# A change to a kernel

A Trainium2 kernel in raw Bass. Each change is traced through the code before it is run; then its result is given, and at the end why.

## The inputs

From the reference program:

~~~python
kernel_name = 'mk_lm_tower_d1_tok_ids512_r4_09cfe0'
~~~

The reference program's inputs, by name, type and shape:

~~~text
x: int32 [16, 256]
L0_tok_W: float32 [128, 50257]
L0_tok_b: float32 [128]
L0_attn_omega: float32 [128]
L0_attn_log_gamma: float32 [128]
L0_attn_dt: float32 []
L0_attn_W_psi: float32 [256, 128]
L0_attn_b_psi: float32 [256]
L0_attn_W_phi: float32 [256, 128]
L0_attn_b_phi: float32 [256]
L0_attn_W_bs: float32 [128, 128]
L0_attn_b_bs: float32 [128]
L0_attn_W_btx: float32 [128, 128]
L0_attn_b_btx: float32 [128]
L0_attn_W_bth: float32 [128, 256]
L0_attn_b_bth: float32 [128]
L0_attn_w_gate: float32 [1, 128]
L0_attn_b_gate: float32 [1]
L0_attn_tau: float32 [1]
L0_attn_beta: float32 [1]
L0_attn_mimo_w: float32 [16, 8, 8]
L0_attn_band_idx: int32 [4, 32]
L0_ffn_Ws: float32 [128, 8]
L0_ffn_bs: float32 [8]
L0_ffn_W1: float32 [8, 128, 512]
L0_ffn_b1: float32 [8, 512]
L0_ffn_W2: float32 [8, 512, 128]
L0_ffn_b2: float32 [8, 128]
~~~

## The kernel

This version passes the check below. Parts that the changes do not touch are left out, as marked.

~~~python
from contextlib import ExitStack
import numpy as np
import concourse.bass as bass
from concourse import mybir
ALU = mybir.AluOpType
ACT = mybir.ActivationFunctionType
AX = mybir.AxisListType
F32 = mybir.dt.float32
I32 = mybir.dt.int32
P = 128
BATCH, SEQ, D = 16, 256, 128
T = BATCH * SEQ
TILES = T // P
GT = 4
GN = GT * P
GB = GN // SEQ
G = T // GN
BANDS = 4
BW = D // BANDS
E = 8
F = 512
FC = F // P
REGION = T + P
DUMMY = E * REGION
SLOTS = TILES + E
RC = D + 4
LN_EPS = 1e-5
NORM_EPS2 = 1e-24
TWO_PI = 2.0 * np.pi
PI_A = 6.28125
PI_B = float(np.float32(TWO_PI - PI_A))
PI_C = float(TWO_PI - PI_A - PI_B)
ROUND = 12582912.0
W_PSI, W_PHI, W_BS, W_BTX, W_BTH, W_GATE, W_MIMO, W_PHIN = 0, 2, 4, 5, 6, 8, 9, 10
NW = 12
(C_BPSI, C_BPHI, C_BBS, C_BBTX, C_BBTH, C_OMEGA, C_LGAM, C_DT, C_BGATE, C_TAU, C_BETA) = (0, 2, 4, 5, 6, 7, 8, 9, 10, 11, 12)
NC = 13
K_ADT, K_NR, K_R, K_NBG, K_BT, K_TINV, K_BETA, K_RL, K_T = range(9)
def lm_tower(nc, ids, emb, emb_b, wcat, vecs, band, gate_ws, gate_bs, w1, b1, w2, b2, out):
    sorted_rows = nc.dram_tensor("sorted_rows", [DUMMY + P, RC], F32, kind="Internal").ap()
    out_rows = out.rearrange("b l d -> (b l) d")
    with ExitStack() as ctx:
        def sb(name, shape, dt=F32):
            return ctx.enter_context(nc.sbuf_tensor(name, shape, dt))
        def sem(name):
            return ctx.enter_context(nc.semaphore(name))
        bank = [ctx.enter_context(nc.psum_tensor(f"bank{i}", [P, 512], F32)) for i in range(8)]
        idx = sb("idx", [P, TILES], I32)
        embb = sb("embb", [P, D])
        W = sb("W", [P, NW, P])
# ... lines 51 to 54 left out
        gbs = sb("gbs", [P, E])
        w1s = sb("w1s", [P, E, F])
        w2s = sb("w2s", [P, E, FC * D])
        b1s = sb("b1s", [P, E, F])
        b2s = sb("b2s", [P, E, D])
        kv = sb("kv", [P, 9])
        ident = sb("ident", [P, P])
        upper = sb("upper", [P, P])
        ones = sb("ones", [P, P])
        iota_p = sb("iota_p", [P, 1])
        iota_t = sb("iota_t", [P, SEQ])
        tab = sb("tab", [P, 3, SEQ])
        decay = sb("decay", [P, 2 * GB, SEQ])
        selz = sb("selz", [P, 3, 3 * BANDS])
        sel5 = sb("sel5", [P, BANDS + 1])
        selT = sb("selT", [3 * BANDS, 2, P])
        mimoC = sb("mimoC", [3 * BANDS, P])
        wq = sb("wq", [P, 2, BANDS + 1])
        bq = sb("bq", [P, 2, BANDS])
        bphib = sb("bphib", [P, 2, P])
        tokid = sb("tokid", [P, TILES])
        expb = sb("expb", [P, E])
        eights = sb("eights", [P, E])
        padrow = sb("padrow", [P, RC])
        rows_buf = sb("rows_buf", [P, SLOTS * RC])
        feat = rows_buf[:, 0:TILES * D].rearrange("p (a b) -> p a b", b=D)
        xr = rows_buf[:, :].rearrange("p (a b) -> p a b", b=RC)
# ... lines 82 to 85 left out
        xn = sb("xn", [P, GT, D])
        xT = sb("xT", [P, 4, GN])
        rot = sb("rot", [P, 4, GN])
        ang = rot[:, 0, :].rearrange("p (a t) -> p a t", a=2)
        psi = sb("psi", [P, 2, 2, GN])
        gate = sb("gate", [P, 2, GN])
        sp_a = sb("sp_a", [P, 2, GN])
        sp_m = sb("sp_m", [P, 2, GN])
        sp_l = sb("sp_l", [P, 2, GN])
        ga = sb("ga", [P, GN])
        wg = sb("wg", [P, GN])
        u = sb("u", [P, 2, GN])
        g_s = sb("g_s", [P, 2, GN])
        hprev = sb("hprev", [P, 2 * GB, SEQ + 1])
        hpad = sb("hpad", [P, 2 * GB, SEQ + 2])
        fir = sb("fir", [P, 2, GN])
        rnd = fir[:, :, 0:SEQ]
        H = sb("H", [P, 3, 2, GN])
        hsq = sb("hsq", [P, 2, GN])
        xp = sb("xp", [P, 4, GN])
        NSTAT = 10
        st = sb("st", [P, GT, NSTAT, BANDS + 1])
        bt_ = sb("bnd_t", [P, 20, GT, 2, BANDS])
        t12 = sb("t12", [P, GT, 3 * BANDS])
        t12T = sb("t12T", [3 * BANDS, GN])
        e4 = sb("e4", [P, 2, GT, BANDS])
        lns = sb("lns", [P, 2, GT])
        uu = sb("uu", [P, 2, GN])
        row = sb("row", [P, 2, GT, RC])
        hf = sb("hf", [P, GT, D])
        bnd = sb("bnd", [P, GT, 6])
        mvd = sb("mvd", [P, GT, 2])
        ds_ = sb("ds_", [P, 4, GT])
        x2 = sb("x2", [P, GT, D])
        x2T = sb("x2T", [P, GN])
        lg = sb("lg", [P, GT, E])
        lt = sb("lt", [P, 4, GT, E])
        ex = sb("ex", [P, GT, E])
        oh = sb("oh", [P, GT, E])
        lm = sb("lm", [P, 4, GT])
        pos = sb("pos", [P, 3, GT, E])
        posi = sb("posi", [P, 2, GT], I32)
        base = sb("base", [P, 2, E])
        mp = sb("mp", [P, 8, E])
        mcmp = fir[:, 0, 0:E * TILES].rearrange("p (a b) -> p a b", b=TILES)
        mcmp2 = fir[:, 1, 0:SLOTS * E].rearrange("p (a b) -> p a b", b=E)
        mt = sb("mt", [P, 7, SLOTS])
        iota_s = sb("iota_s", [P, SLOTS])
# ... lines 134 to 136 left out
                           for r in range(2) for c in (0, 2 * P))
        tick = sb("tick", [P, 1])
        yid = sb("yid", [P, 2, 1], I32)
        names = (
            "idx_in embb_in setup_in weights_in gathered0 gathered1 "
            "pads_made consts_made angles_made lgam_exp decay_log tables_made sel_made sel_turned setup_made "
            "z_stats z_factors xn_made xn_turned xT_made "
            "psi_proj psi_read gate_proj gate_exp gate_made bs_proj bs_read sp1_made w1_made hprev_made "
            "bth_proj bth_read sp2_made w2_made H_made hsq_made phi_proj prod_made "
            "stats_sum stats_copied logits4 exps4 sum4 lnsum4 log4 soft4 t12_made t12_turned t12_copied spread uu_made mixed "
            "h2_stats x2_made x2_turned x2T_made router_logits logits_read shifted8 exps8 onehot_made "
            "ranks_made pos_made scattered0 scattered1 "
            "plan_made padded rows_in0 rows_in1 rows_in2 rows_in3 rows_in4 rows_in5 rows_in6 rows_in7 "
            "y2_made y2_turned y2T_made hidden hidden_b hidden_g hidden_turned hT_made y_sum y_made "
            "put0 put1 put_ticks y_steps rows_ready "
            "pool_steps act_steps dve_steps f_act_steps").split()
        S = {n: sem(n) for n in names}
        class Steps:
            def __init__(self, eng, name):
                self.eng, self.sem, self.n = eng, S[name], 0
            def go(self, ins):
                self.n += 1
                ins.then_inc(self.sem, 1)
            def wait(self):
                self.eng.wait_ge(self.sem, self.n)
            def __call__(self, ins):
                self.go(ins)
                self.wait()
        def wait(eng, name, n):
            if n > 0:
                eng.wait_ge(S[name], min(n, G))
        def bc(ap, axis, shape):
            return ap.unsqueeze(axis).broadcast_to(shape)
        def rsqrt(step, eng, y, v, t):
            step(eng.tensor_scalar(y.bitcast(I32), v.bitcast(I32), -0.5, 1597463007.0, ALU.mult, ALU.add))
            for _ in range(3):
                step(eng.tensor_tensor(t, y, y, ALU.mult))
                step(eng.tensor_tensor(t, t, v, ALU.mult))
                step(eng.tensor_scalar(t, t, -0.5, 1.5, ALU.mult, ALU.add))
                step(eng.tensor_tensor(y, y, t, ALU.mult))
        def tiles(buf, g):
            return buf[:, g * GT:(g + 1) * GT]
        def at(buf, i):
            if isinstance(i, int):
                return buf[:, i, :]
            return buf[:, bass.ds(i, 1), :].rearrange("p a b -> p (a b)")
        def expert(eng, t):
            return eng.value_load(plan[0:1, t:t + 1] if isinstance(t, int) else plan[0:1, bass.ds(t, 1)],
                                  min_val=0, max_val=E - 1)
        def pipeline(eng, stages):
            first, last = 6, SLOTS - 2
            def slot(t, k, whole):
                for lead, stage in stages:
                    if whole or 0 <= t + k + lead < SLOTS:
                        stage(t + k + lead, (k + lead) % 2)
# ... lines 192 to 224 left out
            def load(t, k):
                r = sp.value_load(plan[0:1, bass.ds(SLOTS + t, 1)], min_val=0, max_val=DUMMY)
                sp.dma_start(at(xr, t), sorted_rows[bass.ds(r, P), :]).then_inc(S[f"rows_in{k}"], 16)
# ... lines 228 to 240 left out
        def _(pool):
# ... lines 242 to 244 left out
            def gather(g):
                for t in range(g * GT, (g + 1) * GT):
                    pool.indirect_dma_start(
                        out=feat[:, t, :], out_offset=None, in_=emb,
                        in_offset=bass.IndirectOffsetOnAxis(ap=idx[:, t:t + 1], axis=0),
                    ).then_inc(S[f"gathered{g % 2}"], 16)
            gather(0)
            step(pool.memset(padrow[:, :], 0.0))
            pool.memset(padrow[:, D + 3:D + 4], float(T)).then_inc(S["pads_made"], 1)
            kw = dict(allow_small_or_imprecise_dtypes=True)
            step(pool.memset(ones[:, :], 1.0))
            step(pool.memset(ident[:, :], 0.0))
            step(pool.memset(upper[:, :], 1.0))
            step(pool.affine_select(out=ident[:, :], in_=ident[:, :], compare_op=ALU.not_equal, fill=1.0,
                                    base=0, pattern=[[-1, P]], channel_multiplier=1))
            step(pool.affine_select(out=upper[:, :], in_=upper[:, :], compare_op=ALU.is_gt, fill=0.0,
                                    base=0, pattern=[[1, P]], channel_multiplier=-1))
            step(pool.iota(iota_p[:, :], pattern=[[0, 1]], base=0, channel_multiplier=1, **kw))
            step(pool.iota(iota_t[:, :], pattern=[[1, SEQ]], base=0, channel_multiplier=0, **kw))
            step(pool.iota(iota_s[:, :], pattern=[[1, SLOTS]], base=0, channel_multiplier=0, **kw))
            step(pool.iota(tokid[:, :], pattern=[[P, TILES]], base=0, channel_multiplier=1, **kw))
            step(pool.iota(expb[:, :], pattern=[[REGION, E]], base=0, channel_multiplier=0, **kw))
            step(pool.iota(eights[:, :], pattern=[[-1, E]], base=E, channel_multiplier=0, **kw))
            step(pool.memset(hprev[:, :, :], 0.0))
            step(pool.memset(hpad[:, :, :], 0.0))
            step(pool.memset(selz[:, :, :], 0.0))
            step(pool.memset(sel5[:, :], 1.0))
            step(pool.memset(decay[:, :, :], 1.0))
            step(pool.memset(decay[:, :, 0:1], 0.0))
            pool.memset(base[:, 0, :], 0.0).then_inc(S["consts_made"], 1)
            gather(1)
            def z_factors(g):
                p = g % 2
                pool.wait_ge(S["z_stats"], g + 1)
                if g >= 2:
                    pool.wait_ge(S["xn_made"], g - 1)
# ... lines 281 to 292 left out
            B = lambda k: bt_[:, k, :, :, :]
# ... lines 294 to 297 left out
            def bands_a(g):
                pool.wait_ge(S["stats_copied"], g + 1)
                if g == 0:
                    pool.wait_ge(S["setup_made"], 1)
                s1, s2, x12, x34, q = (st[:, :, 2 * k:2 * k + 2, 0:BANDS] for k in range(5))
                v, t2 = v2(1), v2(3)
                step(ts(m, st[:, :, 0:2, BANDS], 1.0 / D, 0.0, ALU.mult, ALU.add))
                step(ts(v, st[:, :, 2:4, BANDS], 1.0 / D, 0.0, ALU.mult, ALU.add))
                step(tt(t2, m, m, ALU.mult))
                step(tt(v, v, t2, ALU.subtract))
# ... lines 308 to 310 left out
                Q = B(5)
# ... lines 312 to 343 left out
                tt(e4[:, 0, :, :], ab, mx[:, :, 2:3].broadcast_to([P, GT, BANDS]), ALU.subtract)\
                    .then_inc(S["logits4"], 1)
            def bands_b(g):
                pool.wait_ge(S["exps4"], g + 1)
                ex4, sm, ck, fn, mf = e4[:, 1, :, :], v4(18), v4(13), B(12), B(10)
                step(tt(sm[:, :, 0:2], ex4[:, :, 0:2], ex4[:, :, 2:4], ALU.add))
                tt(lns[:, 0, :], sm[:, :, 0], sm[:, :, 1], ALU.add).then_inc(S["sum4"], 1)
                pool.wait_ge(S["lnsum4"], g + 1)
                tt(e4[:, 0, :, :], e4[:, 0, :, :], bc(lns[:, 1, :], 2, [P, GT, BANDS]), ALU.subtract)\
                    .then_inc(S["log4"], 1)
                pool.wait_ge(S["soft4"], g + 1)
                step(ts(ck, ex4, float(BANDS) / BW, None, ALU.mult))
                step(tt(fn, al, bc(ck, 2, full), ALU.mult))
# ... lines 357 to 360 left out
                if g >= 1:
                    pool.wait_ge(S["t12_turned"], g)
                step(ts(t12[:, :, 0:BANDS], fn[:, :, 0, :], 1.0, 0.0, ALU.mult, ALU.add))
                step(ts(t12[:, :, BANDS:2 * BANDS], fn[:, :, 1, :], -1.0, 0.0, ALU.mult, ALU.add))
                tt(t12[:, :, 2 * BANDS:], mf[:, :, 1, :], mf[:, :, 0, :], ALU.subtract).then_inc(S["t12_made"], 1)
            def scatter(g):
                p = g % 2
                pool.wait_ge(S["pos_made"], g + 1)
                for j in range(GT):
                    pool.indirect_dma_start(
                        out=sorted_rows, out_offset=bass.IndirectOffsetOnAxis(ap=posi[:, p, j:j + 1], axis=0),
                        in_=row[:, p, j, :], in_offset=None,
                    ).then_inc(S[f"scattered{p}"], 16)
            def next_gather(g):
                pool.wait_ge(S[f"gathered{g % 2}"], 16 * GT * (g // 2))
                gather(g)
# ... lines 377 to 392 left out
            def put(t, k):
                if not (isinstance(t, int) and t == 0):
                    pool.wait_ge(S["put_ticks"], t)
                pool.wait_ge(S["y_made"], t + 1)
                tt(tick[:, :], ones[:, 0:1], ones[:, 0:1], ALU.mult).then_inc(S["put_ticks"], 1)
                pool.indirect_dma_start(
                    out=out_rows, out_offset=bass.IndirectOffsetOnAxis(ap=yid[:, k, :], axis=0),
                    in_=yo[:, k, :], in_offset=None, bounds_check=T - 1, oob_is_err=False,
                ).then_inc(S[f"put{k}"], 16)
            for k in range(2):
# ... lines 403 to 407 left out
        def _(act):
            A = act.activation
# ... lines 410 to 414 left out
            act.wait_ge(S["angles_made"], 1)
            A(tab[:, 0:2, :], ang[:, :, :], ACT.Sin).then_inc(S["tables_made"], 1)
            A(tab[:, 2, :], ang[:, 0, :], ACT.Sin).then_inc(S["tables_made"], 1)
            def xT_copy(g):
                act.wait_ge(S["xn_turned"], g + 1)
                wait(act, "stats_sum", g - 3)
                A(xT[:, g % 4, :], bank[6][:, :], ACT.Copy).then_inc(S["xT_made"], 1)
            def gate_exp(g):
                act.wait_ge(S["gate_proj"], g + 1)
                if g == 0:
                    act.wait_ge(S["setup_made"], 1)
                A(ga[:, :], bank[2][:, :], ACT.Exp, bias=kv[:, K_NBG:K_NBG + 1], scale=-1.0)\
                    .then_inc(S["gate_exp"], 1)
            def gate_rest(g):
                p = g % 2
                act.wait_ge(S["gate_exp"], g + 1)
                if g >= 2:
                    act.wait_ge(S["w2_made"], g - 1)
                step(A(gate[:, p, :], ga[:, :], ACT.Ln, bias=1.0))
                A(gate[:, p, :], gate[:, p, :], ACT.Exp, scale=-1.0).then_inc(S["gate_made"], 1)
            def softplus(g, k, proj, read, used, done, x, bias):
                act.wait_ge(S[proj], g + 1)
                if g >= 1:
                    act.wait_ge(S[used], g)
                step.go(A(sp_m[:, k, :], x[:, :], ACT.Relu, bias=bias))
                A(sp_a[:, k, :], x[:, :], ACT.Abs, bias=bias).then_inc(S[read], 1)
                act.wait_ge(S[read], g + 1)
                step(A(sp_a[:, k, :], sp_a[:, k, :], ACT.Exp, scale=-1.0))
                A(sp_l[:, k, :], sp_a[:, k, :], ACT.Ln, bias=1.0).then_inc(S[done], 1)
            def exps4(g):
                act.wait_ge(S["logits4"], g + 1)
                A(e4[:, 1, :, :], e4[:, 0, :, :], ACT.Exp).then_inc(S["exps4"], 1)
                act.wait_ge(S["sum4"], g + 1)
                A(lns[:, 1, :], lns[:, 0, :], ACT.Ln).then_inc(S["lnsum4"], 1)
                act.wait_ge(S["log4"], g + 1)
                A(e4[:, 1, :, :], e4[:, 0, :, :], ACT.Exp).then_inc(S["soft4"], 1)
            xT_copy(0)
            xT_copy(1)
            for i in range(G + 5):
                if 0 <= i - 3 < G:
                    act.wait_ge(S["t12_turned"], i - 2)
                    wait(act, "mixed", i - 3)
                    A(t12T[:, :], bank[7][0:3 * BANDS, :], ACT.Copy).then_inc(S["t12_copied"], 1)
                if 0 <= i - 1 < G:
                    softplus(i - 1, 1, "bth_proj", "bth_read", "w2_made", "sp2_made", bank[6], kv[:, K_BT:K_BT + 1])
                if 0 <= i < G:
                    gate_exp(i)
                if 0 <= i - 4 < G:
                    act.wait_ge(S["shifted8"], i - 3)
                    A(ex[:, :, :], lt[:, 0, :, :], ACT.Exp).then_inc(S["exps8"], 1)
                if 0 <= i < G:
                    gate_rest(i)
                    softplus(i, 0, "bs_proj", "bs_read", "w1_made", "sp1_made", bank[3], vec[:, C_BBS:C_BBS + 1])
                if 0 <= i - 2 < G:
                    exps4(i - 2)
                if 0 <= i - 1 < G:
                    g = i - 1
                    act.wait_ge(S["H_made"], g + 1)
                    wait(act, "stats_sum", g)
                    A(hsq[:, :, :], H[:, g % 3, :, :], ACT.Square).then_inc(S["hsq_made"], 1)
                if 0 <= i - 3 < G:
                    g = i - 3
                    act.wait_ge(S["x2_turned"], g + 1)
                    wait(act, "router_logits", g)
                    A(x2T[:, :], bank[3][:, :], ACT.Copy).then_inc(S["x2T_made"], 1)
                if 0 <= i - 1 < G:
                    g = i - 1
                    act.wait_ge(S["stats_sum"], g + 1)
                    wait(act, "logits4", g)
                    A(st[:, :, :, :].rearrange("p a b c -> p (a b c)"),
                      bank[7][:, 0:GT * NSTAT * (BANDS + 1)], ACT.Copy).then_inc(S["stats_copied"], 1)
                if i + 2 < G:
                    xT_copy(i + 2)
            def gelu(t, k):
                act.wait_ge(S["hidden_b"], t + 1)
                if not (isinstance(t, int) and t < 2):
                    act.wait_ge(S["hidden_turned"], t - 1)
                A(hg[:, k, :], hb[:, k, :], ACT.Gelu).then_inc(S["hidden_g"], 1)
            def hT_copy(t, k):
                act.wait_ge(S["hidden_turned"], t + 1)
                if not (isinstance(t, int) and t < 2):
                    act.wait_ge(S["y_sum"], t - 1)
                A(hT[:, k, :], bank[4 + k][:, :], ACT.Copy).then_inc(S["hT_made"], 1)
            pipeline(act, ((0, gelu), (-2, hT_copy)))
        @block.tensor
        def _(pe):
            mm = pe.matmul
            pe.wait_ge(S["sel_made"], 1)
            pe.wait_ge(S["setup_in"], 80)
            for s in range(2):
                pe.transpose(bank[0][0:3 * BANDS, s * P:(s + 1) * P], selz[:, s, :], ident[:, :])
            mm(bank[1][0:3 * BANDS, 0:P], selz[:, 2, :], W[:, W_MIMO, :], start=True, stop=True)
            for r in range(2):
                mm(bank[2][:, r * 5:r * 5 + 5], W[:, W_PHIN + r, :], sel5[:, :], start=True, stop=True)
            for r in range(2):
                last = mm(bank[3][:, r * 4:r * 4 + 4], bphib[:, r, :], sel5[:, 0:BANDS], start=True, stop=True)
            last.then_inc(S["sel_turned"], 1)
            def turn(dst, src, done):
                for j in range(GT):
                    last = pe.transpose(dst[:, j * P:(j + 1) * P], src[:, j, :], ident[:, :])
                last.then_inc(S[done], 1)
            def z_turn(g):
                pe.wait_ge(S["xn_made"], g + 1)
                wait(pe, "xT_made", g)
                wait(pe, "bth_read", g - 2)
                turn(bank[6], xn, "xn_turned")
            def psi_project(g):
                pe.wait_ge(S["xT_made"], g + 1)
                wait(pe, "psi_read", g)
                for r in range(2):
                    last = mm(bank[r][:, :], W[:, W_PSI + r, :], xT[:, g % 4, :], start=True, stop=True)
                last.then_inc(S["psi_proj"], 1)
# ... lines 527 to 530 left out
            for i in range(G + 5):
                if 0 <= i - 3 < G:
                    pe.wait_ge(S["t12_made"], i - 2)
                    wait(pe, "stats_copied", i - 1)
                    wait(pe, "pos_made", i - 4)
                    for j in range(GT):
                        last = pe.transpose(bank[7][0:3 * BANDS, j * P:(j + 1) * P], t12[:, j, :], ident[:, :])
                    last.then_inc(S["t12_turned"], 1)
                if 0 <= i - 1 < G:
                    g = i - 1
                    pe.wait_ge(S["hprev_made"], g + 1)
                    wait(pe, "xT_made", i + 2)
                    mm(bank[6][:, :], W[:, W_BTX, :], xT[:, g % 4, :], start=True, stop=False)
                    for r in range(2):
                        last = mm(bank[6][:, :], W[:, W_BTH + r, :], hprev[:, r * GB:(r + 1) * GB, 0:SEQ],
                                  start=False, stop=(r == 1))
                    last.then_inc(S["bth_proj"], 1)
                if 0 <= i - 3 < G:
                    pe.wait_ge(S["t12_copied"], i - 2)
                    wait(pe, "prod_made", i - 1)
                    for r in range(2):
                        last = mm(bank[4 + r][:, :], selT[:, r, :], t12T[:, :], start=True, stop=True)
                    last.then_inc(S["spread"], 1)
                if 0 <= i - 4 < G:
                    g = i - 4
                    pe.wait_ge(S["x2T_made"], g + 1)
                    wait(pe, "t12_copied", i - 2)
                    wait(pe, "stats_copied", i - 1)
                    wait(pe, "pos_made", g)
                    for j in range(GT):
                        last = mm(bank[7][:, j * E:(j + 1) * E], x2T[:, j * P:(j + 1) * P], gws[:, :],
                                  start=True, stop=True)
                    last.then_inc(S["router_logits"], 1)
                if 0 <= i < G:
                    x = xT[:, i % 4, :]
                    wait(pe, "h2_stats", i - 3)
                    mm(bank[2][:, :], W[:, W_GATE, :], x, start=True, stop=True).then_inc(S["gate_proj"], 1)
                    wait(pe, "x2T_made", i - 3)
                    mm(bank[3][:, :], W[:, W_BS, :], x, start=True, stop=True).then_inc(S["bs_proj"], 1)
                if 0 <= i - 4 < G:
                    pe.wait_ge(S["onehot_made"], i - 3)
                    for j in range(GT + 1):
                        o = bank[7][:, j * E:(j + 1) * E]
                        for s in range(j):
                            last = mm(o, ones[:, :], oh[:, s, :], start=(s == 0), stop=(s == j - 1 and j == GT))
                        if j < GT:
                            last = mm(o, upper[:, :], oh[:, j, :], start=(j == 0), stop=True)
                    last.then_inc(S["ranks_made"], 1)
                if 0 <= i - 3 < G:
                    g = i - 3
                    pe.wait_ge(S["uu_made"], g + 1)
                    wait(pe, "gate_exp", i + 1)
                    wait(pe, "h2_stats", g)
                    for j in range(GT):
                        c = slice(j * P, (j + 1) * P)
                        for r in range(2):
                            mm(bank[2][:, c], uu[:, r, c], W[:, W_MIMO, :], start=(r == 0), stop=False)
                        last = mm(bank[2][:, c], t12T[:, c], mimoC[:, :], start=False, stop=True)
                    last.then_inc(S["mixed"], 1)
                if 0 <= i - 1 < G:
                    g = i - 1
                    wait(pe, "prod_made", g)
                    wait(pe, "uu_made", i - 2)
                    for r in range(2):
                        last = mm(bank[4 + r][:, :], W[:, W_PHI + r, :], xT[:, g % 4, :], start=True, stop=True)
                    last.then_inc(S["phi_proj"], 1)
                if i + 1 < G:
                    psi_project(i + 1)
                if 0 <= i - 1 < G:
                    g = i - 1
                    pe.wait_ge(S["hsq_made"], g + 1)
                    pe.wait_ge(S["prod_made"], g + 1)
                    wait(pe, "stats_copied", g)
                    wait(pe, "t12_copied", i - 2)
                    wait(pe, "pos_made", i - 3)
                    for j in range(GT):
                        c = slice(j * P, (j + 1) * P)
                        srcs = [H[:, g % 3, 0, c], H[:, g % 3, 1, c], hsq[:, 0, c], hsq[:, 1, c]]
                        srcs += [xp[:, k, c] for k in range(4)] + [xT[:, g % 4, c]] * 2
                        for k, s in enumerate(srcs):
                            o = (j * NSTAT + k) * (BANDS + 1)
                            rhs = sel5[:, :] if k < 8 else wq[:, k - 8, :]
                            last = mm(bank[7][:, o:o + BANDS + 1], s, rhs, start=True, stop=True)
                    last.then_inc(S["stats_sum"], 1)
                if 0 <= i - 3 < G:
                    pe.wait_ge(S["x2_made"], i - 2)
                    wait(pe, "bs_read", i + 1)
                    wait(pe, "x2T_made", i - 3)
                    turn(bank[3], x2, "x2_turned")
                if i + 2 < G:
                    z_turn(i + 2)
            pe.wait_ge(S["weights_in"], 64)
            pe.wait_ge(S["plan_made"], 1)
            def x_turn(t, k):
                pe.wait_ge(S["y2_made"], t + 1)
                if not (isinstance(t, int) and t < 2):
                    pe.wait_ge(S["y2T_made"], t - 1)
                pe.transpose(bank[k][:, 0:P], y2[:, k, :], ident[:, :]).then_inc(S["y2_turned"], 1)
            def up(t, k):
                pe.wait_ge(S["y2T_made"], t + 1)
                if not (isinstance(t, int) and t < 2):
                    pe.wait_ge(S["hidden_b"], t - 1)
                e = expert(pe, t)
                mm(bank[2 + k][:, :], y2T[:, k, :], at(w1s, e), start=True, stop=True).then_inc(S["hidden"], 1)
            def h_turn(t, k):
                pe.wait_ge(S["hidden_g"], t + 1)
                if not (isinstance(t, int) and t < 2):
                    pe.wait_ge(S["hT_made"], t - 1)
                for c in range(FC):
                    last = pe.transpose(bank[4 + k][:, c * P:(c + 1) * P], hg[:, k, c * P:(c + 1) * P], ident[:, :])
                last.then_inc(S["hidden_turned"], 1)
            def down(t, k):
                pe.wait_ge(S["hT_made"], t + 1)
                if not (isinstance(t, int) and t < 2):
                    pe.wait_ge(S["y_made"], t - 1)
                e = expert(pe, t)
                for c in range(FC):
                    w = w2s[:, bass.ds(e, 1), c * D:(c + 1) * D].rearrange("p a b -> p (a b)")
                    last = mm(bank[6 + k][:, 0:D], hT[:, k, c * P:(c + 1) * P], w, start=(c == 0), stop=(c == FC - 1))
                last.then_inc(S["y_sum"], 1)
            pipeline(pe, ((1, x_turn), (0, up), (-2, h_turn), (-3, down)))
        @block.vector
        def _(dve):
# ... lines 654 to 671 left out
            step(ts(ang[:, 1, :], iota_t[:, :], kc(K_ADT), col(C_OMEGA), ALU.mult, ALU.mult))
            step.go(cp(ang[:, 0, :], ang[:, 1, :]))
            step.go(ts(rnd[:, 0, :], ang[:, 1, :], 1.0 / TWO_PI, 0.25, ALU.mult, ALU.add))
            step.go(ts(rnd[:, 1, :], ang[:, 1, :], 1.0 / TWO_PI, None, ALU.mult))
# ... lines 676 to 681 left out
            ts(ang[:, :, :], ang[:, :, :], 3.1415925, -3.1415925, ALU.min, ALU.max).then_inc(S["angles_made"], 1)
            step(cp(bandf[:, :], bandi[:, :]))
            step(ts(bandf[:, :], bandf[:, :], iota_p[:, 0:1], None, ALU.is_equal))
            step(dve.tensor_reduce(sel5[:, 0:BANDS], bandf[:, :].rearrange("p (k w) -> p k w", k=BANDS), AX.X, ALU.add))
            for r in range(2):
                step.go(ts(bphib[:, r, :], ones[:, :], col(C_BPHI + r), None, ALU.mult))
            for s in range(3):
                step.go(cp(selz[:, s, s * BANDS:(s + 1) * BANDS], sel5[:, 0:BANDS]))
            step.wait()
            cp(kc(K_T), kc(K_BT)).then_inc(S["sel_made"], 1)
            dve.wait_ge(S["sel_turned"], 1)
            step.go(cp(selT[:, :, :], bank[0][0:3 * BANDS, 0:2 * P].rearrange("p (a b) -> p a b", a=2)))
            step.go(cp(mimoC[:, :], bank[1][0:3 * BANDS, 0:P]))
            step.go(cp(wq[:, :, :], bank[2][:, 0:10].rearrange("p (a b) -> p a b", a=2)))
            step.go(cp(bq[:, :, :], bank[3][:, 0:8].rearrange("p (a b) -> p a b", a=2)))
            dve.wait_ge(S["tables_made"], 3)
            step.wait()
            step(ts(decay[:, :, :], decay[:, :, :], kc(K_R), None, ALU.mult))
            cp(kc(K_T), kc(K_R)).then_inc(S["setup_made"], 1)
            def rsqrt_v(y, v, t):
                step(ts(y.bitcast(I32), v.bitcast(I32), -0.5, 1597463007.0, ALU.mult, ALU.add))
                for _ in range(3):
                    step(tt(t, y, y, ALU.mult))
                    step(stt(t, t, -0.5, v, ALU.mult, ALU.mult))
                    step(stt(y, t, 1.5, y, ALU.add, ALU.mult))
# ... lines 707 to 738 left out
            def cs2(k):
                return bc(tab[:, k:k + 2, :], 2, [P, 2, GB, SEQ])
# ... lines 741 to 754 left out
            def scan(g, k, made, w_made, dst, t0, turned=None):
# ... lines 756 to 769 left out
                step.wait()
                if k == 0 and g >= 1:
                    dve.wait_ge(S["bth_proj"], g)
                for r in range(2):
# ... lines 774 to 778 left out
            def scout(g):
                scan(g, 0, "sp1_made", "w1_made", hprev, 1).then_inc(S["hprev_made"], 1)
            def main_scan(g):
                scan(g, 1, "sp2_made", "w2_made", hpad, 2)
                step.wait()
                tap = lambda k: hpad[:, :, 2 - k:2 - k + SEQ]
                f4 = fir[:, :, :].rearrange("p r (b t) -> p (r b) t", b=GB)
                h4 = H[:, g % 3, :, :].rearrange("p r (b t) -> p (r b) t", b=GB)
                step(stt(f4, tap(1), 4.0, tap(0), ALU.mult, ALU.add))
                if g >= 3:
                    dve.wait_ge(S["stats_sum"], g - 2)
                tt(h4, f4, tap(2), ALU.add).then_inc(S["H_made"], 1)
            def products(g):
                dve.wait_ge(S["H_made"], g + 1)
                dve.wait_ge(S["phi_proj"], g + 1)
                if g >= 1:
                    dve.wait_ge(S["stats_sum"], g)
                for k, (hr, pr) in enumerate(((0, 0), (1, 1), (0, 1), (1, 0))):
                    last = stt(xp[:, k, :], bank[4 + pr][:, :], col(C_BPHI + pr), H[:, g % 3, hr, :], ALU.add, ALU.mult)
                    if k < 3:
                        step.go(last)
                last.then_inc(S["prod_made"], 1)
            def weigh(g):
                dve.wait_ge(S["spread"], g + 1)
                if g >= 1:
                    dve.wait_ge(S["mixed"], g)
                step.go(tt(uu[:, 0, :], H[:, g % 3, 0, :], bank[4][:, :], ALU.mult))
                tt(uu[:, 1, :], H[:, g % 3, 1, :], bank[5][:, :], ALU.mult).then_inc(S["uu_made"], 1)
            def residual(g):
                p = g % 2
                dve.wait_ge(S["mixed"], g + 1)
                if g >= 2:
                    dve.wait_ge(S[f"scattered{p}"], 16 * GT * (g // 2))
                h2 = row[:, p, :, 0:D]
                step(tt(h2, tiles(feat, g), bank[2][:, :].rearrange("p (a b) -> p a b", a=GT), ALU.add))
                for j in range(GT):
                    step.go(dve.bn_stats(bnd[:, j, :], h2[:, j, :]))
                step.wait()
                for j in range(GT):
                    last = dve.bn_aggr(mvd[:, j, :], bnd[:, j, :])
                    if j < GT - 1:
                        step.go(last)
                    else:
                        last.then_inc(S["h2_stats"], 1)
                dve.wait_ge(S["h2_stats"], g + 1)
                v, y, t = (ds_[:, k, :] for k in range(3))
                step(ts(v, mvd[:, :, 1], LN_EPS, None, ALU.add))
                rsqrt_v(y, v, t)
                step.go(cp(row[:, p, :, D:D + 1], y.unsqueeze(2)))
                step.go(cp(row[:, p, :, D + 3:D + 4], tiles(tokid, g).unsqueeze(2)))
                step(stt(row[:, p, :, D + 1:D + 2], mvd[:, :, 0:1], -1.0, y.unsqueeze(2), ALU.mult, ALU.mult))
            def x2_rows(g):
                p = g % 2
                if g >= 1:
                    dve.wait_ge(S["x2_turned"], g)
                for j in range(GT):
                    last = ts(x2[:, j, :], row[:, p, j, 0:D], row[:, p, j, D:D + 1], row[:, p, j, D + 1:D + 2],
                              ALU.mult, ALU.add)
                    if j < GT - 1:
                        step.go(last)
                last.then_inc(S["x2_made"], 1)
            def route(g):
# ... lines 841 to 850 left out
                step(dve.tensor_reduce(lm[:, 1, :], first, AX.X, ALU.max))
                tt(oh[:, :, :], first, bc(lm[:, 1, :], 2, e3), ALU.is_equal).then_inc(S["onehot_made"], 1)
            def place(g):
                p = g % 2
# ... lines 855 to 866 left out
                step(dve.tensor_reduce(lm[:, 3, :], b, AX.X, ALU.add))
                cp(posi[:, p, :], lm[:, 3, :]).then_inc(S["pos_made"], 1)
            z_stats(0)
            z_stats(1)
# ... lines 871 to 922 left out
            step.wait()
            cp(plan[:, 2 * SLOTS:], mp[:, 5, :]).then_inc(S["plan_made"], 1)
            dve.wait_ge(S["plan_made"], 1)
            dve.wait_ge(S["weights_in"], 64)
            def f_in(t, k):
                dve.wait_ge(S["rows_ready"], t + 1)
                if not (isinstance(t, int) and t < 2):
                    dve.wait_ge(S["y2_turned"], t - 1)
                ts(y2[:, k, :], at(xr, t)[:, 0:D], at(xr, t)[:, D:D + 1], at(xr, t)[:, D + 1:D + 2], ALU.mult, ALU.add)\
                    .then_inc(S["y2_made"], 1)
            def f_turned(t, k):
                dve.wait_ge(S["y2_turned"], t + 1)
                if not (isinstance(t, int) and t < 2):
                    dve.wait_ge(S["hidden"], t - 1)
                cp(y2T[:, k, :], bank[k][:, 0:P]).then_inc(S["y2T_made"], 1)
            def f_bias(t, k):
                dve.wait_ge(S["hidden"], t + 1)
                if not (isinstance(t, int) and t < 2):
                    dve.wait_ge(S["hidden_g"], t - 1)
                e = expert(dve, t)
                tt(hb[:, k, :], bank[2 + k][:, :], at(b1s, e), ALU.add).then_inc(S["hidden_b"], 1)
            def f_out(t, k):
                dve.wait_ge(S["y_sum"], t + 1)
                if not (isinstance(t, int) and t < 2):
                    dve.wait_ge(S[f"put{k}"], 8 * (t - k))
                e = expert(dve, t)
                tt(yb[:, k, :], bank[6 + k][:, 0:D], at(b2s, e), ALU.add).then_inc(S["y_steps"], 1)
                cp(yid[:, k, :], at(xr, t)[:, D + 3:D + 4]).then_inc(S["y_steps"], 1)
                dve.wait_ge(S["y_steps"], 2 * t + 2)
                stt(yo[:, k, :], yb[:, k, :], at(xr, t)[:, D + 2:D + 3], at(xr, t)[:, 0:D], ALU.mult, ALU.add)\
                    .then_inc(S["y_made"], 1)
            pipeline(dve, ((2, f_in), (1, f_turned), (0, f_bias), (-3, f_out)))
def kernel(x, L0_tok_W, L0_tok_b, L0_attn_omega, L0_attn_log_gamma, L0_attn_dt, L0_attn_W_psi, L0_attn_b_psi,
# ... lines 956 to 993 left out
    args = [nc.dram_tensor(f"in_{k}", a.shape, mybir.dt.from_np(a.dtype), kind="ExternalInput").ap()
            for k, a in arrays.items()]
    out = nc.dram_tensor("out", (BATCH, SEQ, D), F32, kind="ExternalOutput").ap()
# ... lines 997 to 1000 left out
~~~

## The check

Each version is built for the chip and then run in the instruction-level simulator with its race detector on. The run must end, and the outputs must be finite and agree with the reference within bounds. A version can fail by a data race, a semaphore race, a deadlock, NaN or inf, wrong values, a read of memory that it has not written, or a refusal by the build. The simulator fills memory that was never written with NaN and refuses most reads of bytes that still belong to an earlier tile. The race detector takes semaphore waits and drains, with what follows from them, as order. Queue order serves between TensorE's matmuls and transposes, except in the row-tile case below; on another engine it does not order a compute instruction's write after an earlier compute instruction's read, whatever the distance. It also counts as data races, when nothing orders them, two engines on one PSUM bank and 32-partition quadrant, reads included; two matmuls from different row tiles of one tiling mode into one bank and quadrant; and two Pool instructions in which different Q7 cores both read or both write the same 16 partitions, the cores being counted from each operand's start partition. A wait on an engine's compute instruction covers its earlier compute instructions. Most reads of SBUF or PSUM bytes last written under another tensor's name are refused, padding included.

## Change 1, to the kernel above

~~~diff
--- before.py
+++ after.py
@@ -7,6 +7,7 @@
 AX = mybir.AxisListType
 F32 = mybir.dt.float32
 I32 = mybir.dt.int32
+BF16 = mybir.dt.bfloat16
 P = 128
 BATCH, SEQ, D = 16, 256, 128
 T = BATCH * SEQ
@@ -31,6 +32,9 @@
 PI_B = float(np.float32(TWO_PI - PI_A))
 PI_C = float(TWO_PI - PI_A - PI_B)
 ROUND = 12582912.0
+NSUM_W = BANDS + 1
+NPROD = 8
+NROW = (NPROD + 2) * NSUM_W
 W_PSI, W_PHI, W_BS, W_BTX, W_BTH, W_GATE, W_MIMO, W_PHIN = 0, 2, 4, 5, 6, 8, 9, 10
 NW = 12
 (C_BPSI, C_BPHI, C_BBS, C_BBTX, C_BBTH, C_OMEGA, C_LGAM, C_DT, C_BGATE, C_TAU, C_BETA) = (0, 2, 4, 5, 6, 7, 8, 9, 10, 11, 12)
@@ -61,15 +65,18 @@
         ident = sb("ident", [P, P])
         upper = sb("upper", [P, P])
         ones = sb("ones", [P, P])
+        upper16 = sb("upper16", [P, P], BF16)
+        ones16 = sb("ones16", [P, P], BF16)
         iota_p = sb("iota_p", [P, 1])
         iota_t = sb("iota_t", [P, SEQ])
         tab = sb("tab", [P, 3, SEQ])
         decay = sb("decay", [P, 2 * GB, SEQ])
         selz = sb("selz", [P, 3, 3 * BANDS])
-        sel5 = sb("sel5", [P, BANDS + 1])
+        selw = sb("selw", [P, 2 * NROW - NSUM_W])
+        sel5 = selw[:, NROW - NSUM_W:NROW]
         selT = sb("selT", [3 * BANDS, 2, P])
         mimoC = sb("mimoC", [3 * BANDS, P])
-        wq = sb("wq", [P, 2, BANDS + 1])
+        wq = sb("wq", [P, NROW])
         bq = sb("bq", [P, 2, BANDS])
         bphib = sb("bphib", [P, 2, P])
         tokid = sb("tokid", [P, TILES])
@@ -103,16 +110,15 @@
         H = sb("H", [P, 3, 2, GN])
         hsq = sb("hsq", [P, 2, GN])
         xp = sb("xp", [P, 4, GN])
-        NSTAT = 10
-        st = sb("st", [P, GT, NSTAT, BANDS + 1])
+        st = sb("st", [P, GT, NPROD + 2, NSUM_W])
+        turned = sb("turned", [NROW, GN])
         bt_ = sb("bnd_t", [P, 20, GT, 2, BANDS])
         t12 = sb("t12", [P, GT, 3 * BANDS])
-        t12T = sb("t12T", [3 * BANDS, GN])
+        t12T = turned[0:3 * BANDS, :]
         e4 = sb("e4", [P, 2, GT, BANDS])
         lns = sb("lns", [P, 2, GT])
         uu = sb("uu", [P, 2, GN])
         row = sb("row", [P, 2, GT, RC])
-        hf = sb("hf", [P, GT, D])
         bnd = sb("bnd", [P, GT, 6])
         mvd = sb("mvd", [P, GT, 2])
         ds_ = sb("ds_", [P, 4, GT])
@@ -121,7 +127,7 @@
         lg = sb("lg", [P, GT, E])
         lt = sb("lt", [P, 4, GT, E])
         ex = sb("ex", [P, GT, E])
-        oh = sb("oh", [P, GT, E])
+        oh = sb("oh", [P, GT, E], BF16)
         lm = sb("lm", [P, 4, GT])
         pos = sb("pos", [P, 3, GT, E])
         posi = sb("posi", [P, 2, GT], I32)
@@ -143,7 +149,7 @@
             "z_stats z_factors xn_made xn_turned xT_made "
             "psi_proj psi_read gate_proj gate_exp gate_made bs_proj bs_read sp1_made w1_made hprev_made "
             "bth_proj bth_read sp2_made w2_made H_made hsq_made phi_proj prod_made "
-            "stats_sum stats_copied logits4 exps4 sum4 lnsum4 log4 soft4 t12_made t12_turned t12_copied spread uu_made mixed "
+            "stats_sum sums_copied stats_turned stats_copied logits4 exps4 sum4 lnsum4 log4 soft4 t12_made t12_turned t12_copied spread uu_made mixed mixed_copied mixed_turned "
             "h2_stats x2_made x2_turned x2T_made router_logits logits_read shifted8 exps8 onehot_made "
             "ranks_made pos_made scattered0 scattered1 "
             "plan_made padded rows_in0 rows_in1 rows_in2 rows_in3 rows_in4 rows_in5 rows_in6 rows_in7 "
@@ -259,6 +265,8 @@
                                     base=0, pattern=[[-1, P]], channel_multiplier=1))
             step(pool.affine_select(out=upper[:, :], in_=upper[:, :], compare_op=ALU.is_gt, fill=0.0,
                                     base=0, pattern=[[1, P]], channel_multiplier=-1))
+            step(pool.tensor_copy(upper16[:, :], upper[:, :]))
+            step(pool.tensor_copy(ones16[:, :], ones[:, :]))
             step(pool.iota(iota_p[:, :], pattern=[[0, 1]], base=0, channel_multiplier=1, **kw))
             step(pool.iota(iota_t[:, :], pattern=[[1, SEQ]], base=0, channel_multiplier=0, **kw))
             step(pool.iota(iota_s[:, :], pattern=[[1, SLOTS]], base=0, channel_multiplier=0, **kw))
@@ -268,7 +276,9 @@
             step(pool.memset(hprev[:, :, :], 0.0))
             step(pool.memset(hpad[:, :, :], 0.0))
             step(pool.memset(selz[:, :, :], 0.0))
-            step(pool.memset(sel5[:, :], 1.0))
+            step(pool.memset(selw[:, :], 0.0))
+            step(pool.memset(wq[:, :], 0.0))
+            step(pool.memset(sel5[:, BANDS:], 1.0))
             step(pool.memset(decay[:, :, :], 1.0))
             step(pool.memset(decay[:, :, 0:1], 0.0))
             pool.memset(base[:, 0, :], 0.0).then_inc(S["consts_made"], 1)
@@ -421,6 +431,7 @@
                 A(xT[:, g % 4, :], bank[6][:, :], ACT.Copy).then_inc(S["xT_made"], 1)
             def gate_exp(g):
                 act.wait_ge(S["gate_proj"], g + 1)
+                wait(act, "mixed_turned", g - 3)
                 if g == 0:
                     act.wait_ge(S["setup_made"], 1)
                 A(ga[:, :], bank[2][:, :], ACT.Exp, bias=kv[:, K_NBG:K_NBG + 1], scale=-1.0)\
@@ -454,6 +465,7 @@
                 if 0 <= i - 3 < G:
                     act.wait_ge(S["t12_turned"], i - 2)
                     wait(act, "mixed", i - 3)
+                    wait(act, "stats_turned", i - 1)
                     A(t12T[:, :], bank[7][0:3 * BANDS, :], ACT.Copy).then_inc(S["t12_copied"], 1)
                 if 0 <= i - 1 < G:
                     softplus(i - 1, 1, "bth_proj", "bth_read", "w2_made", "sp2_made", bank[6], kv[:, K_BT:K_BT + 1])
@@ -465,6 +477,9 @@
                 if 0 <= i < G:
                     gate_rest(i)
                     softplus(i, 0, "bs_proj", "bs_read", "w1_made", "sp1_made", bank[3], vec[:, C_BBS:C_BBS + 1])
+                if 0 <= i - 3 < G:
+                    act.wait_ge(S["mixed"], i - 2)
+                    A(ga[:, :], bank[2][:, :], ACT.Copy).then_inc(S["mixed_copied"], 1)
                 if 0 <= i - 2 < G:
                     exps4(i - 2)
                 if 0 <= i - 1 < G:
@@ -472,17 +487,19 @@
                     act.wait_ge(S["H_made"], g + 1)
                     wait(act, "stats_sum", g)
                     A(hsq[:, :, :], H[:, g % 3, :, :], ACT.Square).then_inc(S["hsq_made"], 1)
+                if 0 <= i - 1 < G:
+                    g = i - 1
+                    act.wait_ge(S["stats_sum"], g + 1)
+                    A(turned[:, :], bank[7][0:NROW, :], ACT.Copy).then_inc(S["sums_copied"], 1)
+                    act.wait_ge(S["stats_turned"], g + 1)
+                    wait(act, "logits4", g)
+                    A(st[:, :, :, :].rearrange("p a b c -> p (a b c)"), bank[7][:, 0:GT * NROW], ACT.Copy)\
+                        .then_inc(S["stats_copied"], 1)
                 if 0 <= i - 3 < G:
                     g = i - 3
                     act.wait_ge(S["x2_turned"], g + 1)
                     wait(act, "router_logits", g)
                     A(x2T[:, :], bank[3][:, :], ACT.Copy).then_inc(S["x2T_made"], 1)
-                if 0 <= i - 1 < G:
-                    g = i - 1
-                    act.wait_ge(S["stats_sum"], g + 1)
-                    wait(act, "logits4", g)
-                    A(st[:, :, :, :].rearrange("p a b c -> p (a b c)"),
-                      bank[7][:, 0:GT * NSTAT * (BANDS + 1)], ACT.Copy).then_inc(S["stats_copied"], 1)
                 if i + 2 < G:
                     xT_copy(i + 2)
             def gelu(t, k):
@@ -572,21 +589,18 @@
                     for j in range(GT + 1):
                         o = bank[7][:, j * E:(j + 1) * E]
                         for s in range(j):
-                            last = mm(o, ones[:, :], oh[:, s, :], start=(s == 0), stop=(s == j - 1 and j == GT))
+                            last = mm(o, ones16[:, :], oh[:, s, :], start=(s == 0), stop=(s == j - 1 and j == GT))
                         if j < GT:
-                            last = mm(o, upper[:, :], oh[:, j, :], start=(j == 0), stop=True)
+                            last = mm(o, upper16[:, :], oh[:, j, :], start=(j == 0), stop=True)
                     last.then_inc(S["ranks_made"], 1)
                 if 0 <= i - 3 < G:
                     g = i - 3
                     pe.wait_ge(S["uu_made"], g + 1)
                     wait(pe, "gate_exp", i + 1)
                     wait(pe, "h2_stats", g)
-                    for j in range(GT):
-                        c = slice(j * P, (j + 1) * P)
-                        for r in range(2):
-                            mm(bank[2][:, c], uu[:, r, c], W[:, W_MIMO, :], start=(r == 0), stop=False)
-                        last = mm(bank[2][:, c], t12T[:, c], mimoC[:, :], start=False, stop=True)
-                    last.then_inc(S["mixed"], 1)
+                    for r in range(2):
+                        mm(bank[2][:, :], W[:, W_MIMO, :], uu[:, r, :], start=(r == 0), stop=False)
+                    mm(bank[2][:, :], mimoC[:, :], t12T[:, :], start=False, stop=True).then_inc(S["mixed"], 1)
                 if 0 <= i - 1 < G:
                     g = i - 1
                     wait(pe, "prod_made", g)
@@ -594,24 +608,36 @@
                     for r in range(2):
                         last = mm(bank[4 + r][:, :], W[:, W_PHI + r, :], xT[:, g % 4, :], start=True, stop=True)
                     last.then_inc(S["phi_proj"], 1)
+                if 0 <= i - 3 < G:
+                    pe.wait_ge(S["mixed_copied"], i - 2)
+                    for j in range(GT):
+                        c = slice(j * P, (j + 1) * P)
+                        last = pe.transpose(bank[2][:, c], ga[:, c], ident[:, :])
+                    last.then_inc(S["mixed_turned"], 1)
                 if i + 1 < G:
                     psi_project(i + 1)
                 if 0 <= i - 1 < G:
                     g = i - 1
-                    pe.wait_ge(S["hsq_made"], g + 1)
-                    pe.wait_ge(S["prod_made"], g + 1)
+                    pe.wait_ge(S["H_made"], g + 1)
                     wait(pe, "stats_copied", g)
                     wait(pe, "t12_copied", i - 2)
                     wait(pe, "pos_made", i - 3)
+                    mm(bank[7][0:NROW, :], wq[:, :], xT[:, g % 4, :], start=True, stop=False)
+                    for k in range(2):
+                        o = NROW - NSUM_W * (k + 1)
+                        mm(bank[7][0:NROW, :], selw[:, o:o + NROW], H[:, g % 3, k, :], start=False, stop=False)
+                    pe.wait_ge(S["hsq_made"], g + 1)
+                    pe.wait_ge(S["prod_made"], g + 1)
+                    srcs = [hsq[:, 0, :], hsq[:, 1, :], xp[:, 0, :], xp[:, 1, :], xp[:, 2, :], xp[:, 3, :]]
+                    for k, x in enumerate(srcs):
+                        o = NROW - NSUM_W * (k + 3)
+                        last = mm(bank[7][0:NROW, :], selw[:, o:o + NROW], x, start=False, stop=(k == len(srcs) - 1))
+                    last.then_inc(S["stats_sum"], 1)
+                    pe.wait_ge(S["sums_copied"], g + 1)
                     for j in range(GT):
-                        c = slice(j * P, (j + 1) * P)
-                        srcs = [H[:, g % 3, 0, c], H[:, g % 3, 1, c], hsq[:, 0, c], hsq[:, 1, c]]
-                        srcs += [xp[:, k, c] for k in range(4)] + [xT[:, g % 4, c]] * 2
-                        for k, s in enumerate(srcs):
-                            o = (j * NSTAT + k) * (BANDS + 1)
-                            rhs = sel5[:, :] if k < 8 else wq[:, k - 8, :]
-                            last = mm(bank[7][:, o:o + BANDS + 1], s, rhs, start=True, stop=True)
-                    last.then_inc(S["stats_sum"], 1)
+                        last = pe.transpose(bank[7][:, j * NROW:(j + 1) * NROW], turned[:, j * P:(j + 1) * P],
+                                            ident[0:NROW, 0:NROW])
+                    last.then_inc(S["stats_turned"], 1)
                 if 0 <= i - 3 < G:
                     pe.wait_ge(S["x2_made"], i - 2)
                     wait(pe, "bs_read", i + 1)
@@ -692,7 +718,7 @@
             dve.wait_ge(S["sel_turned"], 1)
             step.go(cp(selT[:, :, :], bank[0][0:3 * BANDS, 0:2 * P].rearrange("p (a b) -> p a b", a=2)))
             step.go(cp(mimoC[:, :], bank[1][0:3 * BANDS, 0:P]))
-            step.go(cp(wq[:, :, :], bank[2][:, 0:10].rearrange("p (a b) -> p a b", a=2)))
+            step.go(cp(wq[:, NPROD * NSUM_W:], bank[2][:, 0:10]))
             step.go(cp(bq[:, :, :], bank[3][:, 0:8].rearrange("p (a b) -> p a b", a=2)))
             dve.wait_ge(S["tables_made"], 3)
             step.wait()
@@ -806,7 +832,7 @@
                 tt(uu[:, 1, :], H[:, g % 3, 1, :], bank[5][:, :], ALU.mult).then_inc(S["uu_made"], 1)
             def residual(g):
                 p = g % 2
-                dve.wait_ge(S["mixed"], g + 1)
+                dve.wait_ge(S["mixed_turned"], g + 1)
                 if g >= 2:
                     dve.wait_ge(S[f"scattered{p}"], 16 * GT * (g // 2))
                 h2 = row[:, p, :, 0:D]
~~~

### Trace

1. Hunks in the diff's order.
- `BF16`, `NSUM_W` = 5, `NPROD` = 8, `NROW` = 50 are defined.
- `upper16` and `ones16` are new bf16 buffers. `sel5` becomes columns 45 to 49 of `selw` [128, 95]. `wq` becomes [128, 50].
- `st` keeps its size. `turned` [50, 512] is new and `t12T` is its rows 0 to 11. `hf` goes.
- `oh` becomes bf16.
- Semaphores `sums_copied`, `stats_turned`, `mixed_copied`, `mixed_turned` are added.
- Pool: two copies, two zero memsets, and a narrower memset of ones.
- ACT: a `mixed_turned` wait in `gate_exp`, a `stats_turned` wait before the `t12T` copy, a copy of bank 2 into `ga`, a copy of bank 7 into `turned`, and the `st` copy moved ahead of the `x2T` copy.
- PE: bf16 ranks, `mixed` in feature-major form, turns of `ga` into bank 2, stats as one accumulation plus turns in bank 7.
- DVE: `wq` copy target, and `residual` waits on `mixed_turned`.

2. Space. Per partition `selw` adds 360 bytes, `wq` 160, the bf16 pair 512. `turned` replaces `t12T` at 2048 each. `hf` frees 2048 and `oh` frees 64. The total falls.

3. Do the sliding windows put each sum on the right row? Source n takes `selw[:, o:o + NROW]` with o = 45 - 5n. `sel5` starts at column 45, so it lies at window column 5n. For n = 0 the window is 45:95, exactly the width. For n = 2 (first `hsq`), `k + 3` gives o = 35, so rows 10 to 14. For n = 7, o = 10 and the window 10:60 holds `sel5` at 35 to 39. Rows 40 to 49 come from `wq[:, NPROD * NSUM_W:]`, the ten columns of bank 2 in the old r*5 + c order. Each source adds zero elsewhere. The source order H, H, hsq, hsq, xp0 to xp3, wq matches the old list. The turn puts token block j at columns 50j to 50j+49, so `st` has its (j, k, c) layout unchanged.

4. Are `selw` and `wq` written before use? `step(pool.memset(selw...))` and `step(pool.memset(wq...))` finish before `consts_made`, and column 49 gets 1.0 after the zero memset. Columns 45 to 48 come from the DVE `tensor_reduce`. DVE's own wait on `consts_made` is in left-out lines. PE reads `selw` after `sel_made`; its first stats read of `wq` comes after `H_made`, an instruction DVE issues after `step.wait()` covers the `wq` copy. No byte of either buffer is unwritten.

5. Operand legality. `wq` [128, 50] against `xT` [128, 512] gives [50, 512] fp32, one bank. The turn takes `turned[:, 128 columns]` with `ident[0:NROW, 0:NROW]` and writes [128, 50]; all fp32. `mimoC` [12, 128] against `t12T` [12, 512] gives [128, 512]. The ranks multiply bf16 by bf16 into fp32 PSUM; 0 and 1 are exact in bf16 and the sums accumulate in fp32. `is_equal` writing bf16 is an elementwise operation. How `place` reads `oh` is partly in left-out lines.

6. Accumulation in bank 7. The first matmul has `start=True` with M = 50, so by the Trainium skill's PSUM page it clears the bits of the bank on quadrants 0 and 1, and the other eight add. No other PE instruction stands between them. The wait on `hsq_made` in the middle only leaves the group open. Before it PE waits `stats_copied` g, `t12_copied` i-2 and `pos_made` i-3, so the earlier readers of the bank are done.

7. Bank 7 conflict between ACT and the turns? ACT reads after `stats_sum`; PE then does `pe.wait_ge(S["sums_copied"], g + 1)` before turning; ACT copies the bank into `st` only after `stats_turned`. PE's next writer, the t12 turn, waits `stats_copied` i-1. Every handover carries a semaphore.

8. `turned` is shared with `t12T`; can one overwrite the other? At i = 1 ACT writes `turned` for group 0 and itself waits `stats_turned` 1; i = 2 likewise reaches 2. At i = 3 the `t12T` copy waits `stats_turned` 2, so the turns have read it. Spread and mixed of group 0 read `t12T` next. The following `turned` write at i = 3 stands after `act.wait_ge(S["mixed"], i - 2)` = 1 in ACT's stream, which covers both readers. At i = 5, mixed is 3, groups 0 to 2. At i = 8 the last `turned` write follows mixed 6. At i = 9 and 10 the copy waits `stats_turned` 8 by the clamp and `mixed` 6, then 7. Write after write is ordered through the same PE reads.

9. `ga` has two uses. At i, `gate_exp` writes it and `gate_rest` reads it through `step(...)`, which waits for the Ln; then the mixed copy writes it. `gate_exp(4)` waits `mixed_turned` 1, the turn of group 0 done at i = 3; `gate_exp(7)` waits 4. From i = 8 there is no gate. Does the copy at i = 9 overwrite `ga` while the turn of i = 8 reads it? The copy waits `mixed` 7, which PE issues after those turns, and a wait on an engine's compute instruction covers its earlier compute instructions. This closes for i = 10 too.

10. Bank 2. Mixed waits `gate_exp` i+1 and `h2_stats` g. ACT copies after `mixed`, PE turns after `mixed_copied`, DVE reads after `mixed_turned`. The next `gate_proj` at i+1 waits `h2_stats` i-2, which follows the stepped read of the bank in `residual(i-3)`. The arithmetic holds: sum over k of W[k, m] times uu[k, n], plus the mimoC term, is the transpose of the old sum, and the turn restores tokens on partitions.

11. Deadlock? Trip i = 5, with ACT, PE and DVE. ACT's mixed copy (group 2) needs PE's mixed, which needs spread (ACT's `t12T` copy, earlier), ranks of group 1 (DVE's `onehot_made` 2), `gate_exp` 6 (earlier). Between these on ACT, `softplus(5, 0)` needs `bs_proj` 6, which PE issues before mixed, and `w1_made` 5, from group 4's scan, whose `hprev_made` PE already awaited. `gate_rest` needs `w2_made` 4, which the earlier `softplus(4, 1)` also needs. PE then runs phi, which needs prior `prod_made` and `uu_made` 3, and the turn. `exps4(3)` comes after the mixed copy, but mixed of group 2 needs only `exps4(2)`, from the previous trip.

12. Stats side of the same trip: `stats_sum` needs `hsq_made` (ACT, before `sums_copied`) and `prod_made` (DVE, after phi). ACT's block on `stats_turned` needs only its own `sums_copied`. The moved `x2T` copy follows `x2_turned`, which PE issues after the stats, so the new ACT order matches PE's. `logits4` g was already awaited in `exps4`. DVE's loop order is left out; `residual` now depends on phi and the turn, and neither needs that group's `residual`. At i = 0 to 2 the mixed parts are skipped on all sides; at i = 10 both ACT and PE run group 7. No cycle is visible.

13. Reuse windows of the sources. `xT` slot reuse waits `stats_sum` g-3, `H` waits g-2, `xp` and `hsq` wait g; all nine matmuls precede that increment. The H matmuls start earlier, after `H_made`, so they stay inside the windows.

14. Removed names. `hf` and `NSTAT` have no remaining use in printed lines; left-out lines may hold one, and that cannot be settled here.

15. Weighing. The riskiest new access is the write of `turned` over `t12T`, closed by `act.wait_ge(S["mixed"], i - 2)` and `wait(act, "stats_turned", i - 1)`; next is `ga`, closed by `wait(act, "mixed_turned", g - 3)`. No fault appears in the printed lines. The remaining risk lies in the unseen DVE order and in the readers of `oh`. The version is expected to pass.

Verdict before the run: it passes the check (chance of passing: 85 in 100).

### Result

The version passed the check.

## Why change 1 passed

A near version deadlocked:

~~~text
DeadlockException: Deadlock detected!
simulate(): machine quiescent with 27 timeline(s) still parked — deadlock:
  core 0 I-1309: parked on SemWait { wait: SyncWait { sync_type: semaphore, id: 141, ant_name: Some("stats_copied"), wait_mode: sem_ge_imm, wait_value: Some(3), wait_reg: None }, receive_overhead_ns: 35 }
  core 0 I-2519: parked on SemWait { wait: SyncWait { sync_type: semaphore, id: 158, ant_name: Some("x2_turned"), wait_mode: sem_ge_imm, wait_value: Some(1), wait_reg: None }, receive_overhead_ns: 8 }
[cut]
~~~

From that version to this one:

~~~diff
--- before.py
+++ after.py
@@ -488,9 +488,4 @@
                     wait(act, "stats_sum", g)
                     A(hsq[:, :, :], H[:, g % 3, :, :], ACT.Square).then_inc(S["hsq_made"], 1)
-                if 0 <= i - 3 < G:
-                    g = i - 3
-                    act.wait_ge(S["x2_turned"], g + 1)
-                    wait(act, "router_logits", g)
-                    A(x2T[:, :], bank[3][:, :], ACT.Copy).then_inc(S["x2T_made"], 1)
                 if 0 <= i - 1 < G:
                     g = i - 1
@@ -501,4 +496,9 @@
                     A(st[:, :, :, :].rearrange("p a b c -> p (a b c)"), bank[7][:, 0:GT * NROW], ACT.Copy)\
                         .then_inc(S["stats_copied"], 1)
+                if 0 <= i - 3 < G:
+                    g = i - 3
+                    act.wait_ge(S["x2_turned"], g + 1)
+                    wait(act, "router_logits", g)
+                    A(x2T[:, :], bank[3][:, :], ACT.Copy).then_inc(S["x2T_made"], 1)
                 if i + 2 < G:
                     xT_copy(i + 2)
~~~

The easiest place to break was ACT's order around the new round trip in bank 7. In trip 3 PE sums group 2, then stops at `pe.wait_ge(S["sums_copied"], g + 1)`, value 3. Only later in that trip does it run `turn(bank[3], x2, "x2_turned")` for group 0.

This version keeps ACT in the same order: the copy into `turned` that increments `sums_copied` stands before `act.wait_ge(S["x2_turned"], g + 1)`.

The near version had the `x2T` copy first. ACT then waits for `x2_turned` 1, while PE cannot reach that turn until ACT gives `sums_copied` 3. The message shows a wait on `x2_turned` at 1 and one on `stats_copied` at 3. The first is ACT's. The second is likely Pool's `bands_a(2)`, a victim of the cycle. PE's own wait is in the cut part, so its place is read from the code.

The kernel before the change could keep the old order, because its PE stats ended in `stats_sum` without waiting for an ACT copy in the middle. The deciding rule comes from the code and the message: each engine's stream waits in order, so two engines with crossed waits both stop.

On a chip. No chip run of this version is shown, and a pass in the simulator leaves that open.

The trace in hindsight. Step 12 decided it: "The moved `x2T` copy follows `x2_turned`, which PE issues after the stats, so the new ACT order matches PE's". That is the difference from the near version, though the step did not spell out the old order's cycle.

Step 7 is false for trip 1: "PE's next writer, the t12 turn". The t12 turn starts at trip 3, so after trip 1 the next writer of bank 7 is trip 2's stats, guarded by `wait(pe, "stats_copied", g)`, value 1. The conclusion stands.

Steps 5, 12 and 14 left DVE's order, `place` and other uses of `hf` or `NSTAT` open in left-out lines; the pass settles these for the check.

To carry over. When a change adds a round trip between two engines inside one loop trip, list both engines' waits and increments in stream order, and check that no older wait on one stands before the new increment while its producer stands behind the new wait on the other.
